# Second-layer expert gating: gate shares spread over partitions through DRAM broadcast loads instead of selection matmuls, with the multiply split between two engines

A Trainium2 kernel in Tile, reviewed for correctness before it was run.

## The reference

~~~python
import numpy as np
import jax
import jax.numpy as jnp
def _softmax(x, axis=-1):
    return jax.nn.softmax(x, axis=axis)
def _gelu(x):
    return jax.nn.gelu(x, approximate=True)
def _silu(x):
    return jax.nn.silu(x)
def _sigmoid(x):
    return jax.nn.sigmoid(x)
def _layernorm(x, axis=-1, eps=1e-05):
    m = jnp.mean(x, axis=axis, keepdims=True)
    v = jnp.var(x, axis=axis, keepdims=True)
    return (x - m) / jnp.sqrt(v + eps)
def _scatter_add(tgt, idx, src, axis=0):
    return tgt.at[idx].add(src)
def _segment_sum(src, seg, n):
    return jax.ops.segment_sum(src, seg, n)
kernel_name = 'mk_xattn_ffn_d2_seqx_r8_ca89b7'
def setup_inputs(seed: int=0):
    np.random.seed(seed)
    _w = jnp.asarray
    def _rec_inputs():
        import jax
        import jax.numpy as jnp
        _rk = jax.random.key(seed)
        x = 7.22e-05 + 1 * jax.random.normal(jax.random.fold_in(_rk, 1), (64, 128, 128), jnp.float32)
        _lenS = 128 - jax.random.randint(jax.random.fold_in(_rk, 7), (64,), 0, max(1, 128 // 4) + 1, jnp.int32)
        _lenS2 = 120 - jax.random.randint(jax.random.fold_in(_rk, 8), (64,), 0, max(1, 120 // 4) + 1, jnp.int32)
        fside_BxSxS_0 = 4.13588e-05 + 0.999923 * jax.random.normal(jax.random.fold_in(_rk, 11), (64, 128, 128), jnp.float32)
        _ctx_1024P = jax.random.normal(jax.random.fold_in(_rk, 12), (64, 16, 128), jnp.float32)
        _ctx_1024c = jax.random.dirichlet(jax.random.fold_in(_rk, 512), 0.3 * jnp.ones((16,), jnp.float32), (64, 120))
        _ctx_1024t = jnp.einsum('bsk,bkd->bsd', _ctx_1024c, _ctx_1024P)
        _ctx_1024t = _ctx_1024t * jax.lax.rsqrt(jnp.mean(jnp.square(_ctx_1024t)) + 1e-12) * 0.953939
        ctx_1024 = -0.000761806 + 0.999296 * (_ctx_1024t + 0.3 * jax.random.normal(jax.random.fold_in(_rk, 612), (64, 120, 128), jnp.float32))
        return (x, fside_BxSxS_0, ctx_1024)
    x, fside_BxSxS_0, ctx_1024 = _rec_inputs()
    def _L0_xattn_setup():
        import jax, jax.numpy as jnp
        import numpy as np
        DIM = 128
        HEADS = 16
        HEAD_DIM = DIM // HEADS
        B, N1, N2, SLOTS = (8, 128, 128, 64)
        key = jax.random.key(seed)
        ks = jax.random.split(key, 12)
        s = 1.0 / np.sqrt(DIM)
        return {'x1': jax.random.normal(ks[0], (B, N1, DIM), dtype=jnp.float32), 'x2': jax.random.normal(ks[1], (B, N2, DIM), dtype=jnp.float32), 'memory_k': jax.random.normal(ks[2], (B, SLOTS, DIM), dtype=jnp.float32), 'memory_v': jax.random.normal(ks[3], (B, SLOTS, DIM), dtype=jnp.float32), 'Wq': jax.random.normal(ks[4], (DIM, DIM), dtype=jnp.float32) * s, 'bq': jnp.zeros((DIM,), dtype=jnp.float32), 'Wk': jax.random.normal(ks[5], (DIM, DIM), dtype=jnp.float32) * s, 'bk': jnp.zeros((DIM,), dtype=jnp.float32), 'Wv': jax.random.normal(ks[6], (DIM, DIM), dtype=jnp.float32) * s, 'bv': jnp.zeros((DIM,), dtype=jnp.float32), 'Wp': jax.random.normal(ks[7], (DIM, DIM), dtype=jnp.float32) * s, 'bp': jnp.zeros((DIM,), dtype=jnp.float32)}
    _L0_xattn_all = _L0_xattn_setup()
    _L0_xattn_in = {k: v for k, v in _L0_xattn_all.items() if k in ('Wq', 'bq', 'Wk', 'bk', 'Wv', 'bv', 'Wp', 'bp')}
    del _L0_xattn_all
    def _L0_ffn_setup():
        import jax, jax.numpy as jnp
        import numpy as np
        TOP_K = 2
        key = jax.random.key(seed)
        k1, k2, k3, k4 = jax.random.split(key, 4)
        B, S, H, F, E = (2, 256, 128, 352, 8)
        hidden_states = jax.random.normal(k1, (B, S, H), dtype=jnp.float32)
        wqkv = jax.random.normal(k2, (3 * E, H), dtype=jnp.float32) * 0.02
        w1 = jax.random.normal(k3, (E, 2 * F, H), dtype=jnp.float32) * 0.02
        w2 = jax.random.normal(k4, (E, H, F), dtype=jnp.float32) * 0.02
        return {'hidden_states': hidden_states, 'wqkv': wqkv, 'w1': w1, 'w2': w2}
    _L0_ffn_all = _L0_ffn_setup()
    _L0_ffn_in = {k: v for k, v in _L0_ffn_all.items() if k in ('wqkv', 'w1', 'w2')}
    del _L0_ffn_all
    def _L1_xattn_setup():
        import jax, jax.numpy as jnp
        import numpy as np
        D_MODEL = 128
        NUM_HEADS = 16
        def _split_heads(x, num_heads):
            B, S, D = x.shape
            return x.reshape(B, S, num_heads, D // num_heads).transpose(0, 2, 1, 3)
        key = jax.random.key(seed)
        ks = jax.random.split(key, 11)
        B, S, D = (2, 256, D_MODEL)
        s = 1.0 / np.sqrt(D)
        return {'queries': jax.random.normal(ks[0], (B, S, D), jnp.float32), 'keys': jax.random.normal(ks[1], (B, S, D), jnp.float32), 'values': jax.random.normal(ks[2], (B, S, D), jnp.float32), 'W_q': jax.random.normal(ks[3], (D, D), jnp.float32) * s, 'b_q': jnp.zeros((D,), jnp.float32), 'W_k': jax.random.normal(ks[4], (D, D), jnp.float32) * s, 'b_k': jnp.zeros((D,), jnp.float32), 'W_v': jax.random.normal(ks[5], (D, D), jnp.float32) * s, 'b_v': jnp.zeros((D,), jnp.float32), 'W_o': jax.random.normal(ks[6], (D, D), jnp.float32) * s, 'b_o': jnp.zeros((D,), jnp.float32)}
    _L1_xattn_all = _L1_xattn_setup()
    _L1_xattn_in = {k: v for k, v in _L1_xattn_all.items() if k in ('W_q', 'b_q', 'W_k', 'b_k', 'W_v', 'b_v', 'W_o', 'b_o')}
    del _L1_xattn_all
    def _L1_ffn_setup():
        import jax, jax.numpy as jnp
        import numpy as np
        E = 8
        K = 2
        R = 64
        ALPHA = 128.0
        SCALING = ALPHA / R
        key = jax.random.key(seed)
        k0, k1, k2, k3 = jax.random.split(key, 4)
        B, S, D = (4, 512, 128)
        x = jax.random.normal(k0, (B, S, D), jnp.float32)
        Wg = jax.random.normal(k1, (E, D), jnp.float32) * 0.02
        bg = jnp.zeros((E,), jnp.float32)
        W1 = jax.random.normal(k2, (E, R, D), jnp.float32) * (1.0 / np.sqrt(D))
        W2 = jax.random.normal(k3, (E, D, R), jnp.float32) * 0.02
        return {'x': x, 'Wg': Wg, 'bg': bg, 'W1': W1, 'W2': W2}
    _L1_ffn_all = _L1_ffn_setup()
    _L1_ffn_in = {k: v for k, v in _L1_ffn_all.items() if k in ('Wg', 'bg', 'W1', 'W2')}
    del _L1_ffn_all
    return {'x': x, 'fside_BxSxS_0': fside_BxSxS_0, 'ctx_1024': ctx_1024, 'L0_xattn_Wq': _L0_xattn_in['Wq'], 'L0_xattn_bq': _L0_xattn_in['bq'], 'L0_xattn_Wk': _L0_xattn_in['Wk'], 'L0_xattn_bk': _L0_xattn_in['bk'], 'L0_xattn_Wv': _L0_xattn_in['Wv'], 'L0_xattn_bv': _L0_xattn_in['bv'], 'L0_xattn_Wp': _L0_xattn_in['Wp'], 'L0_xattn_bp': _L0_xattn_in['bp'], 'L0_ffn_wqkv': _L0_ffn_in['wqkv'], 'L0_ffn_w1': _L0_ffn_in['w1'], 'L0_ffn_w2': _L0_ffn_in['w2'], 'L1_xattn_W_q': _L1_xattn_in['W_q'], 'L1_xattn_b_q': _L1_xattn_in['b_q'], 'L1_xattn_W_k': _L1_xattn_in['W_k'], 'L1_xattn_b_k': _L1_xattn_in['b_k'], 'L1_xattn_W_v': _L1_xattn_in['W_v'], 'L1_xattn_b_v': _L1_xattn_in['b_v'], 'L1_xattn_W_o': _L1_xattn_in['W_o'], 'L1_xattn_b_o': _L1_xattn_in['b_o'], 'L1_ffn_Wg': _L1_ffn_in['Wg'], 'L1_ffn_bg': _L1_ffn_in['bg'], 'L1_ffn_W1': _L1_ffn_in['W1'], 'L1_ffn_W2': _L1_ffn_in['W2']}
def reference(x, fside_BxSxS_0, ctx_1024, L0_xattn_Wq, L0_xattn_bq, L0_xattn_Wk, L0_xattn_bk, L0_xattn_Wv, L0_xattn_bv, L0_xattn_Wp, L0_xattn_bp, L0_ffn_wqkv, L0_ffn_w1, L0_ffn_w2, L1_xattn_W_q, L1_xattn_b_q, L1_xattn_W_k, L1_xattn_b_k, L1_xattn_W_v, L1_xattn_b_v, L1_xattn_W_o, L1_xattn_b_o, L1_ffn_Wg, L1_ffn_bg, L1_ffn_W1, L1_ffn_W2):
    import jax
    import jax.numpy as jnp
    def _L0_xattn_ref(x1, x2, memory_k, memory_v, Wq, bq, Wk, bk, Wv, bv, Wp, bp):
        import jax, jax.numpy as jnp
        import numpy as np
        DIM = 128
        HEADS = 16
        HEAD_DIM = DIM // HEADS
        B, N1, N2, SLOTS = (8, 128, 128, 64)
        Bn, Nq, C = x1.shape
        H, D = (HEADS, HEAD_DIM)
        scale = D ** (-0.5)
        q = (x1 @ Wq + bq).reshape(Bn, Nq, H, D).transpose(0, 2, 1, 3)
        k = x2 @ Wk + bk
        v = x2 @ Wv + bv
        k = jnp.concatenate([k, memory_k], axis=1)
        v = jnp.concatenate([v, memory_v], axis=1)
        Nkv = k.shape[1]
        k = k.reshape(Bn, Nkv, H, D).transpose(0, 2, 1, 3)
        v = v.reshape(Bn, Nkv, H, D).transpose(0, 2, 1, 3)
        attn = jnp.einsum('bhqd,bhkd->bhqk', q, k) * scale
        attn = jax.nn.softmax(attn, axis=-1)
        out = jnp.einsum('bhqk,bhkd->bhqd', attn, v)
        out = out.transpose(0, 2, 1, 3).reshape(Bn, Nq, C)
        return out @ Wp + bp
    def _L0_ffn_ref(hidden_states, wqkv, w1, w2):
        import jax, jax.numpy as jnp
        import numpy as np
        TOP_K = 2
        b, s, h = hidden_states.shape
        E = w1.shape[0]
        mixed = hidden_states @ wqkv.T
        q, k, v = jnp.split(mixed, 3, axis=-1)
        q = q.astype(jnp.float32)
        k = k.astype(jnp.float32)
        v = v.astype(jnp.float32)
        attn = jax.nn.softmax(q[..., :, None] * k[..., None, :], axis=-1)
        logits = jnp.einsum('bsej,bsj->bse', attn, v).reshape(-1, E)
        top_logits, idx = jax.lax.top_k(logits, TOP_K)
        scores = jax.nn.softmax(top_logits.astype(jnp.float32), axis=-1).astype(hidden_states.dtype)
        N = b * s
        x = hidden_states.reshape(N, h)
        token_ids = jnp.repeat(jnp.arange(N), TOP_K)
        expert_ids = idx.reshape(-1)
        x_rep = x[token_ids]
        out = jnp.zeros_like(x_rep)
        for e in range(E):
            h1 = x_rep @ w1[e].T
            a, g = jnp.split(h1, 2, axis=-1)
            he = jax.nn.silu(a) * g @ w2[e].T
            out = out + jnp.where((expert_ids == e)[:, None], he, jnp.zeros((), out.dtype))
        out = out * scores.reshape(-1, 1)
        combined = out.reshape(N, TOP_K, h).sum(axis=1)
        return combined.reshape(b, s, h)
    def _L1_xattn_ref(queries, keys, values, W_q, b_q, W_k, b_k, W_v, b_v, W_o, b_o):
        import jax, jax.numpy as jnp
        import numpy as np
        D_MODEL = 128
        NUM_HEADS = 16
        def _split_heads(x, num_heads):
            B, S, D = x.shape
            return x.reshape(B, S, num_heads, D // num_heads).transpose(0, 2, 1, 3)
        H = NUM_HEADS
        Q = _split_heads(queries @ W_q.T + b_q, H)
        K = _split_heads(keys @ W_k.T + b_k, H)
        V = _split_heads(values @ W_v.T + b_v, H)
        d = Q.shape[-1]
        scores = jnp.einsum('bhqd,bhkd->bhqk', Q, K) / jnp.sqrt(jnp.asarray(d, Q.dtype))
        attn = jax.nn.softmax(scores, axis=-1)
        out = jnp.einsum('bhqk,bhkd->bhqd', attn, V)
        B, _, S, _ = out.shape
        out = out.transpose(0, 2, 1, 3).reshape(B, S, -1)
        return out @ W_o.T + b_o
    def _L1_ffn_ref(x, Wg, bg, W1, W2):
        import jax, jax.numpy as jnp
        import numpy as np
        E = 8
        K = 2
        R = 64
        ALPHA = 128.0
        SCALING = ALPHA / R
        orig_shape = x.shape
        D = orig_shape[-1]
        xf = x.reshape(-1, D)
        logits = xf @ Wg.T + bg
        top_gates, top_idx = jax.lax.top_k(logits, K)
        top_gates = jax.nn.softmax(top_gates, axis=-1)
        h = jax.nn.gelu(jnp.einsum('nd,erd->enr', xf, W1), approximate=False)
        eout = SCALING * jnp.einsum('enr,edr->ned', h, W2)
        sel = jnp.take_along_axis(eout, top_idx[:, :, None], axis=1)
        out = jnp.sum(top_gates[:, :, None] * sel, axis=1)
        return out.reshape(orig_shape)
    x = x + _L0_xattn_ref(_layernorm(x, axis=-1), fside_BxSxS_0, ctx_1024, ctx_1024, L0_xattn_Wq, L0_xattn_bq, L0_xattn_Wk, L0_xattn_bk, L0_xattn_Wv, L0_xattn_bv, L0_xattn_Wp, L0_xattn_bp)
    x = x + _L0_ffn_ref(_layernorm(x, axis=-1), L0_ffn_wqkv, L0_ffn_w1, L0_ffn_w2)
    x = x + _L1_xattn_ref(_layernorm(x, axis=-1), ctx_1024, ctx_1024, L1_xattn_W_q, L1_xattn_b_q, L1_xattn_W_k, L1_xattn_b_k, L1_xattn_W_v, L1_xattn_b_v, L1_xattn_W_o, L1_xattn_b_o)
    x = x + _L1_ffn_ref(_layernorm(x, axis=-1), L1_ffn_Wg, L1_ffn_bg, L1_ffn_W1, L1_ffn_W2)
    return x
_drawn_inputs = setup_inputs
def setup_inputs(seed=0):
    import zlib
    import numpy as np
    out = dict(_drawn_inputs(seed))
    spreads = {'L0_xattn_bq': (0.0, 0.282),
     'L0_xattn_bk': (0.0, 0.433),
     'L0_xattn_bv': (0.0, 0.1),
     'L0_xattn_bp': (0.0, 0.1),
     'L1_xattn_b_q': (0.0, 0.324),
     'L1_xattn_b_k': (0.0, 0.8),
     'L1_xattn_b_v': (0.0, 0.1),
     'L1_xattn_b_o': (0.0, 0.1),
     'L1_ffn_bg': (0.0, 0.1)}
    factors = {'L0_ffn_wqkv': 6.669, 'L0_ffn_w1': 6.176, 'L0_ffn_w2': 5.792}
    for name, (base, spread) in spreads.items():
        noise = np.random.default_rng([zlib.crc32(name.encode()), seed]).standard_normal(out[name].shape)
        drawn = base * np.exp(spread * noise) if base else spread * noise
        out[name] = jnp.asarray(drawn.astype(out[name].dtype))
    for name, factor in factors.items():
        out[name] = (out[name] * factor).astype(out[name].dtype)
    return out
~~~

## The kernel before

This version passed the check below.

Parts that the change does not touch are left out, as marked.

~~~python
from contextlib import ExitStack
import concourse.bass as bass
import concourse.tile as tile
from concourse import mybir
from concourse.masks import make_identity
from concourse._compat import with_exitstack
F32 = mybir.dt.float32
I32 = mybir.dt.int32
AF = mybir.ActivationFunctionType
ALU = mybir.AluOpType
AX = mybir.AxisListType
PSUM = bass.MemoryType.PSUM
ET = mybir.EngineType
ORDERED = {ET.PE, ET.Activation, ET.DVE, ET.Pool}
B = 64
GB = 4
NG = B // GB
S = 128
D = 128
H = 16
HD = 8
NV = 2
NS = 4
KF = 128
KC = 120
E = 8
ROW = D + E
F = 352
NF = 3
TT = 256
CAP = B * S + TT
NTL = (2 * B * S + E * (TT - 1)) // TT
GA = 10
NA = (2 * GA * GB * S - E * (TT - 1)) // TT
R = 64
EPS = 1e-5
SCALE = HD ** -0.5
BIG = 3.0e38
@with_exitstack
def transformer_kernel(ctx, tc, a, out):
    nc = tc.nc
    const = ctx.enter_context(tc.tile_pool(name="const", bufs=1))
    resid = ctx.enter_context(tc.tile_pool(name="resid", bufs=1))
    xg = []
    for g in range(NG):
        t = resid.tile([S, GB, D], F32, name=f"x_{g}", tag=f"x_{g}")
# ... lines 47 to 54 left out
    ident = const.tile([128, 128], F32, name="ident")
    make_identity(nc, ident)
    power = const.tile([128, 1], F32, name="power")
    nc.vector.memset(power, -0.5)
    def load_const(name, shape, src):
        t = const.tile(shape, F32, name=f"c_{name}", tag=f"c_{name}")
# ... lines 61 to 73 left out
    stat = ctx.enter_context(tc.tile_pool(name="stat", bufs=4))
    rows = ctx.enter_context(tc.tile_pool(name="rows", bufs=2))
    class Norm:
        def __init__(self, n):
            self.mv = const.tile([S, B, 2], F32, name=f"mv_{n}", tag=f"mv_{n}")
            self.rstd = const.tile([S, B], F32, name=f"rstd_{n}", tag=f"rstd_{n}")
            self.n = n
            self.halves = {}
        def stats(self, b):
            if self.n < 2:
                if b % GB == 0:
                    self.halves[b // GB] = stat.tile(
# ... lines 86 to 89 left out
            st = stat.tile([S, 6], F32, name="st", tag="st")
            nc.vector.bn_stats(st, xg[b // GB][:, b % GB, :])
            nc.vector.bn_aggr(self.mv[:, b, :], st)
        def alone(self, b0, b1, xn):
            for b in range(b0, b1):
                st = stat.tile([S, 6], F32, name="st", tag="st")
# ... lines 96 to 105 left out
        def put_together(self, g):
# ... lines 107 to 109 left out
            d = stat.tile([S, 2, GB], F32, name="d", tag="d")
# ... lines 111 to 131 left out
        def normed(self, g, pool=rows, bufs=2, width=D, xn=None, js=range(GB)):
            if xn is None:
                xn = pool.tile([S, GB, width], F32, name="xn", tag="xn", bufs=bufs)
# ... lines 135 to 146 left out
    keep = ctx.enter_context(tc.tile_pool(name="keep", bufs=1))
    K2, VS, NM = [], [], []
    for s in range(2):
        k = keep.tile([128, NV, GB, KF + KC], F32, name=f"k2_{s}", tag=f"k2_{s}")
        K2.append(k)
        v = keep.tile([KF, GB, H // 2, 2, 32], F32, name=f"v_{s}", tag=f"v_{s}")
        VS.append([v])
        m = keep.tile([S, 2, 128], F32, name=f"nm_{s}", tag=f"nm_{s}")
# ... lines 155 to 185 left out
    def attention(layer, w, norm, first, aside):
# ... lines 187 to 190 left out
        with ExitStack() as es:
            work = es.enter_context(tc.tile_pool(name=f"work{layer}", bufs=2))
            banks = es.enter_context(tc.tile_pool(name=f"banks{layer}", bufs=8, space=PSUM))
            k2 = [t[:, :, :, :nk] for t in K2]
            vs = [[cv[0][:n0]] for cv in VS]
            if first:
                for s in range(2):
                    v = work.tile([128, GB, H // 2, 2, 32], F32, name="vc", tag="vc")
# ... lines 199 to 202 left out
            def loads(g):
                n = KF if first else KC
                t = work.tile([D, GB, n], F32, name="kvT", tag="kvT")
# ... lines 206 to 221 left out
            def mtile():
                return banks.tile([128, 512], F32, name="bank", tag="bank")
            def prep_x(g):
                xnT = work.tile([D, GB * S], F32, name="xnT", tag="xnT", bufs=1)
                norm.turned(normed.pop(g), mtile(), xnT)
                xnTs[g] = xnT
                q4s[g] = work.tile([128, GB, NS, S], F32, name="q4", tag="q4", bufs=3 if first else 2)
                if not first:
                    qfs[g] = work.tile([128, GB, S], F32, name="qf", tag="qf")
# ... lines 231 to 249 left out
            def prep_heads(g):
                k4s[g] = work.tile([128, NS, GB, KC], F32, name="k4", tag="k4")
# ... lines 252 to 257 left out
            def prep_batch(j):
                if j == 0:
                    xnT = work.tile([D, GB * S], F32, name="xnT", tag="xnT", bufs=1)
                    xnTs[0] = xnT
                    q4s[0] = work.tile([128, GB, NS, S], F32, name="q4", tag="q4", bufs=3)
# ... lines 263 to 384 left out
            def values(b, v):
# ... lines 386 to 390 left out
                for i in range(2):
                    for c, (_, n) in enumerate(chunks):
                        for ra in range(4):
                            nc.tensor.matmul(
                                pav[32 * ra : 32 * ra + 32, v * S : (v + 1) * S],
                                lhsT=vs[g % 2][c][:, j, 4 * v + ra, i, :],
# ... lines 397 to 399 left out
            def out1(b):
                ov = rows.tile([128, NV * S], F32, name="ov", tag="ov")
                nc.scalar.copy(ov, pavs.pop(b)[:, : NV * S])
                ots[b] = ov
            def out2(b):
                ov = ots.pop(b)
                pt = mtile()
                for v in range(NV):
                    nc.tensor.transpose(pt[:, v * 128 : (v + 1) * 128], ov[:, v * S : (v + 1) * S], ident)
                pt = pt[:, : NV * 128].rearrange("q (h w) -> q h w", w=16)
                rs = stat.tile([S, H], F32, name="rs", tag="rs")
                aside.probe = rs[0:1, 0:1]
                nc.vector.reciprocal(rs, pt[:, :, HD])
                o = rows.tile([S, H, HD], F32, name="o", tag="o")
                nc.vector.tensor_tensor(
                    o, pt[:, :, 0:HD], rs.unsqueeze(2).to_broadcast([S, H, HD]), ALU.mult
                )
                pts[b] = o
            def out3(b):
                pt = mtile()
                nc.tensor.transpose(pt[:, :S], pts.pop(b).rearrange("q h d -> q (h d)"), ident)
                oT = rows.tile([D, S], F32, name="oT", tag="oT")
                nc.scalar.copy(oT, pt[:, :S])
                oTs[b] = oT
            def out4(b):
                po = mtile()
                nc.tensor.matmul(po[:, :D], lhsT=oTs.pop(b), rhs=w["wo"], start=True, stop=True)
                pos_[b] = po
            def out5(b):
# ... lines 429 to 435 left out
            def biased(g):
                nc.gpsimd.tensor_tensor(
                    xg[g], xg[g], w["bo"].unsqueeze(1).to_broadcast([S, GB, D]), ALU.add
                )
            if first:
# ... lines 441 to 450 left out
            else:
                ps_[0] = work.tile([128, nc_, 4, 512], F32, name="p", tag="p")
# ... lines 453 to 460 left out
            for it in range(B + 5):
# ... lines 462 to 466 left out
                def rounds(*which):
                    ba = it if it < B else None
                    bc = it - 2 if 0 <= it - 2 < B else None
                    for r in which:
                        if ba is not None or bc is not None:
# ... lines 472 to 474 left out
                if 2 <= it <= B + 1 and it - 2 not in ps_:
                    ps_[it - 2] = work.tile([128, nc_, 4, 512], F32, name="p", tag="p")
# ... lines 477 to 480 left out
                if first:
# ... lines 482 to 496 left out
                    aside.end(it, work, mtile)
                else:
                    on(3, *vals)
                    rounds(0, 1)
# ... lines 501 to 517 left out
    QM = 2 * GB
    order = const.tile([128, E], F32, name="order")
    for e in range(E):
        nc.vector.memset(order[:, e : e + 1], float(E - e))
    class Router:
        def __init__(self, pool, layer, norm, nlog, wr, logits, chosen, xnT_of, parts, when=(8, 9)):
            self.rp = pool
            self.norm, self.nlog, self.wr = norm, nlog, wr
            self.when, self.layer = when, layer
# ... lines 527 to 542 left out
        def sent(self):
            while self.last or min(self.due[:2]) < 1 << 30:
                if self.last:
                    self.last.pop(0)(self.probe)
                yield self.t + (2 if self.t < 2 * B else 1)
        def front(self):
            for q, gs in enumerate(self.parts):
                for u, g in enumerate(gs):
# ... lines 551 to 558 left out
                    if u == 0:
                        self.lg[q] = self.rp.tile([S, QM, 3 * E], F32, name="lg", tag="lg", bufs=2)[
# ... lines 561 to 565 left out
                    for j in range(GB):
                        nc.tensor.matmul(
                            pl[:, j * self.nlog : (j + 1) * self.nlog],
                            lhsT=xnT[:, j * S : (j + 1) * S], rhs=self.wr, start=True, stop=True,
                        )
                    nc.vector.tensor_copy(
# ... lines 572 to 585 left out
        def tl(self, name, n, w=E):
            return self.rp.tile([S, QM, w], F32, name=name, tag=name)[:, :n, :]
        def best(self, lg, n, l):
            tl = self.tl
            def wide(x):
                return x.to_broadcast([S, n, E])
            order_b = order.unsqueeze(1).to_broadcast([S, n, E])
            def first_at(l, m, name):
                eq = tl("eq", n)
# ... lines 595 to 615 left out
            nc.vector.tensor_tensor(e2, m2, m1, ALU.subtract)
            nc.scalar.activation(e2, e2, AF.Exp)
            yield 0
            l += [one1, one2, e2]
# ... lines 620 to 625 left out
    def logits0(rt, mix, n, l):
        shape = [S, n, E, E]
        q = mix[:, :, 0:E].unsqueeze(3).to_broadcast(shape)
        k = mix[:, :, E : 2 * E].unsqueeze(2).to_broadcast(shape)
        v = mix[:, :, 2 * E : 3 * E].unsqueeze(2).to_broadcast(shape)
        p = rt.rp.tile([S, QM, E, E], F32, name="pp", tag="pp")[:, :n]
        r1, r2 = rt.tl("r1", n), rt.tl("r2", n)
        nc.gpsimd.tensor_tensor(p, q, k, ALU.mult)
        yield 0
        nc.vector.tensor_reduce(r1, p, AX.X, ALU.max)
        nc.gpsimd.tensor_tensor(p, p, r1.unsqueeze(3).to_broadcast(shape), ALU.subtract)
        yield 0
        nc.scalar.activation(p, p, AF.Exp)
        yield 0
        nc.vector.tensor_reduce(r1, p, AX.X, ALU.add)
        nc.gpsimd.tensor_tensor(p, p, v, ALU.mult)
        yield 0
        nc.vector.tensor_reduce(r2, p, AX.X, ALU.add)
        yield 0
        nc.vector.reciprocal(r1, r1)
        nc.vector.tensor_tensor(r2, r2, r1, ALU.mult)
        l.append(r2)
    def logits1(rt, lg, n, l):
        nc.vector.tensor_tensor(lg, lg, bg.unsqueeze(1).to_broadcast([S, n, E]), ALU.add)
        l.append(lg)
        yield 0
    hbm = ctx.enter_context(tc.tile_pool(name="hbm", bufs=1, space=bass.MemoryType.DRAM))
    xs = hbm.tile([E * CAP, ROW], F32, name="xs", tag="xs")
    ys = hbm.tile([NTL * TT, D], F32, name="ys", tag="ys")
    place = ctx.enter_context(tc.tile_pool(name="place", bufs=1))
    at = place.tile([S, B, 2], I32, name="at", tag="at")
    posns = place.tile([S, 2, B], F32, name="posns", tag="posns")
    chosen = place.tile([S, 2, B, E], F32, name="chosen", tag="chosen")
    spacer = place.tile([1, 1], F32, name="spacer", tag="spacer")
    zero = place.tile([S, 2, ROW], F32, name="zero", tag="zero")
    nc.vector.memset(zero, 0.0)
    filled = []
    DEEP = 4
    scatters, spare = [], []
    def scatter(probe, j, k, xn):
        if probe is None:
            nc.gpsimd.memset(spacer, 0.0)
        else:
            nc.gpsimd.tensor_copy(spacer, probe)
        s = nc.gpsimd.indirect_dma_start(
            xs, bass.IndirectOffsetOnAxis(at[:, j, k : k + 1], 0), xn, None
        )
        if scatters:
            tc.declare_no_dep(
                s.ins, group="scatters", keep=[scatters[-DEEP].ins] if len(scatters) >= DEEP else [],
                reason="rows of their own",
            )
        tc.add_to_no_dep_group("scatters", s.ins)
        scatters.append(s)
    def dispatch(rt, q0, n, made, one1, one2, e2):
        m = rt.tl("m", n)
        nc.vector.tensor_tensor(m, one1, one2, ALU.add)
        two = [rt.tl(f"share{k}", n) for k in range(2)]
        for k, (one, share) in enumerate(zip((one1, one2), rt.shares(e2, n))):
            nc.gpsimd.tensor_copy(chosen[:, k, q0 : q0 + n, :], one)
            nc.gpsimd.tensor_tensor(two[k], one, share.to_broadcast([S, n, E]), ALU.mult)
        for u, xn in enumerate(made):
            part = slice(u * GB, u * GB + GB)
            nc.gpsimd.tensor_tensor(xn[:, :, D:], two[0][:, part, :], two[1][:, part, :], ALU.add)
        yield 0
        pm = rt.mtile()[:, : 2 * n * E].rearrange("p (u q e) -> p u q e", u=2, e=E)
        for u, w in enumerate((upper, ones)):
            nc.tensor.matmul(
                pm[:, u].rearrange("p q e -> p (q e)"), lhsT=w, rhs=m.rearrange("p q e -> p (q e)"),
                start=True, stop=True,
            )
        counts = rt.rp.tile([S, 2, E, QM], F32, name="counts", tag="counts")[:, :, :, :n]
        nc.vector.tensor_copy(counts, pm.rearrange("p u q e -> p u e q"))
        yield 0
        sums = rt.rp.tile([S, 1 + E * QM], F32, name="sums", tag="sums")[:, : 1 + E * n]
        nc.vector.memset(sums[:, 0:1], 0.0)
        flat = rt.rp.tile([S, E * QM], F32, name="flat", tag="flat")[:, : E * n]
# ... lines 703 to 708 left out
        start = rt.rp.tile([S, E], F32, name="start", tag="start")
        nc.vector.tensor_tensor(start, filled[-1] if filled else first_row, low[:, :, 0], ALU.subtract)
        after = place.tile([S, E], F32, name=f"filled_{q0}", tag=f"filled_{q0}")
        nc.vector.tensor_tensor(after, start, high[:, :, n - 1], ALU.add)
        filled.append(after)
        yield 0
        row = rt.rp.tile([S, E, QM], F32, name="row", tag="row")[:, :, :n]
        nc.vector.tensor_tensor(row, low, counts[:, 0], ALU.add)
        nc.vector.tensor_tensor(row, row, start.unsqueeze(2).to_broadcast([S, E, n]), ALU.add)
        yield 0
        for k, one in enumerate((one1, one2)):
# ... lines 720 to 725 left out
    rp = ctx.enter_context(tc.tile_pool(name="route", bufs=1))
    until_tiles = ctx.enter_context(ExitStack())
    lists_ = until_tiles.enter_context(tc.tile_pool(name="lists", bufs=1))
    back = place.tile([S, B, 2], I32, name="back", tag="back")
    def small(name, shape, dt=F32):
        return lists_.tile(shape, dt, name=name, tag=name)
    TILES = {}
    U = CAP // TT
    ROUND = 1.5 * 2**23
    row_number = lists_.tile([128, 1], F32, name="row_number", tag="row_number")
# ... lines 736 to 740 left out
    def tiles_before(top, name, more):
# ... lines 742 to 747 left out
        nc.vector.tensor_tensor(
            used, count.unsqueeze(2).to_broadcast(shape), steps256.unsqueeze(1).to_broadcast(shape),
            ALU.is_gt,
        )
# ... lines 752 to 758 left out
    def tile_list(name, n, begin, off):
# ... lines 760 to 764 left out
        nc.vector.tensor_tensor(
            ge, t.unsqueeze(2).to_broadcast(shape),
            begin[0:1, :E].unsqueeze(1).to_broadcast(shape), ALU.is_ge,
        )
        nc.vector.tensor_reduce(te, ge, AX.X, ALU.add)
        yield
        nc.vector.tensor_scalar(te, te, 1.0, None, ALU.subtract)
        nc.vector.tensor_tensor(ge, ge, off[0:1, :].unsqueeze(1).to_broadcast(shape), ALU.mult)
        yield
        nc.vector.tensor_reduce(tr, ge, AX.X, ALU.max)
# ... lines 775 to 786 left out
    def tile_list_by_number(s, n):
        shape = [S, U, E]
        u = steps256.unsqueeze(2).to_broadcast(shape)
        one, at_ = small("one", shape), small("used", [S, E, U])
        one_, at_ = (t.rearrange("p a b -> p (a b)") for t in (one, at_))
# ... lines 792 to 794 left out
        nc.vector.tensor_scalar(n256, n, float(TT), None, ALU.mult)
        nc.vector.tensor_tensor(one, u, s256.unsqueeze(1).to_broadcast(shape), ALU.is_ge)
        yield
        nc.vector.tensor_tensor(at, n256.unsqueeze(1).to_broadcast(shape), u, ALU.is_gt)
        nc.vector.tensor_tensor(one, one, at, ALU.mult)
        yield
# ... lines 801 to 807 left out
        yield
        nc.vector.tensor_tensor(one, at, order.unsqueeze(1).to_broadcast(shape), ALU.mult)
        nc.vector.tensor_reduce(te, one_, AX.X, ALU.add)
        yield
# ... lines 812 to 821 left out
    def lists():
# ... lines 823 to 833 left out
        top = filled[-1]
        nt = tiles_before(top, "b", True)
        yield
        in_a, cut = small("in_a", [S, E]), small("cut", [S, 1 + E])
# ... lines 838 to 848 left out
        for k in range(2):
            got, pos = [], posns[:, k]
            for n, col in enumerate((first, move, order)):
                yield
                prod, by = small("prod", wide), small(f"by_{n}", [S, B])
                nc.vector.tensor_tensor(prod, chosen[:, k], col.unsqueeze(1).to_broadcast(wide), ALU.mult)
                yield
                nc.vector.tensor_reduce(by, prod, AX.X, ALU.add)
# ... lines 857 to 866 left out
            nc.vector.tensor_tensor(
                prod, order.unsqueeze(1).to_broadcast(wide), o.unsqueeze(2).to_broadcast(wide), ALU.is_gt
            )
            yield
            nc.vector.tensor_tensor(prod, prod, u.unsqueeze(2).to_broadcast(wide), ALU.add)
            nc.vector.tensor_tensor(prod, prod, in_a.unsqueeze(1).to_broadcast(wide), ALU.max)
            yield
            nc.vector.tensor_tensor(prod, prod, nt.unsqueeze(1).to_broadcast(wide), ALU.min)
            nc.vector.tensor_reduce(u, prod, AX.X, ALU.add)
            yield
# ... lines 877 to 884 left out
    SLOTS = 5
    READY = []
    def tile_stage(work, mtile):
# ... lines 888 to 890 left out
        def slot(t):
            if t % SLOTS < 3:
                s = work.tile([128, GB, NS, S], F32, name="q4", tag="q4", bufs=3)
                return s.rearrange("p b s q -> p (b s q)")
            s = work.tile([128, GB, H // 2, 2, 32], F32, name="vc", tag="vc")
            return s.rearrange("p b h i w -> p (b h i w)")
        def fetch(t):
            te_i, tr_i = TILES["a" if t < NA else "b"]
            u = (slice(0, 1), slice(t, t + 1)) if t < NA else (slice(t - NA, t - NA + 1), slice(0, 1))
            e = value(te_i[u], E - 1)
            r = value(tr_i[u], E * CAP - TT)
# ... lines 902 to 905 left out
            xT_of[t] = s[:, n + 2 * TT : n + 3 * TT]
            share = s[:, n + 3 * TT : n + 3 * TT + 2].rearrange("p (h d) -> p h d", h=2)
            first_ = scatters[: 2 * GA * GB]
            assert len(first_) == 2 * GA * GB
            for dst, src in ((x, xs[bass.ds(r, TT), :D]), (share, xs[bass.ds(r, TT), bass.ds(e + D, 1)])):
                f = nc.sync.dma_start(dst, src.rearrange("(h p) d -> p h d", p=S))
                if t < NA:
                    tc.declare_no_dep(
# ... lines 914 to 917 left out
                if dst is x:
                    nc.sync.dma_start(
                        w.rearrange("p c f -> p (c f)"),
                        a["w12"][bass.ds(e, 1)].rearrange("e p f -> p (e f)"),
                    )
            w_of[t], x_of[t], share_of[t], y_of[t] = w, x, share, y
        def zeros(e):
            r = value(TILES["top"][:, e : e + 1], E * CAP - TT)
            z = nc.sync.dma_start(xs[bass.ds(r, TT)].rearrange("(h p) d -> p h d", p=S), zero)
            tc.declare_no_dep(z.ins, group="scatters", reason="rows of no token")
            tc.add_to_no_dep_group("scatters", z.ins)
        def turn(t):
            x = x_of.pop(t)
            pt = mtile()[:, :TT]
            for h in range(2):
                nc.tensor.transpose(pt[:, h * S : (h + 1) * S], x[:, h, :], ident)
            nc.scalar.copy(xT_of[t], pt)
        def hidden(t):
            w, xT = w_of[t], xT_of.pop(t)
            p = work.tile([128, 2, 4, 512], F32, name="p", tag="p").rearrange("p c a n -> p (c a n)")
            hT = p[:, : NF * TT].rearrange("p (c t) -> p c t", c=NF)
            for c in range(NF):
                ph = mtile().rearrange("p (u t) -> p u t", u=2)
                for u in range(2):
                    nc.tensor.matmul(
                        ph[:, u, :], lhsT=w[:, c, u * 128 : (u + 1) * 128], rhs=xT, start=True, stop=True
                    )
                sa = p[:, (NF + c) * TT : (NF + c + 1) * TT]
                nc.scalar.activation(sa, ph[:, 0, :], AF.Silu)
                nc.vector.tensor_tensor(hT[:, c, :], sa, ph[:, 1, :], ALU.mult)
            hT_of[t] = hT
        def project(t):
            w, hT = w_of.pop(t), hT_of.pop(t)
            po = mtile()[:, : 2 * D].rearrange("p (h d) -> p h d", h=2)
            for h in range(2):
                for c in range(NF):
                    nc.tensor.matmul(
                        po[:, h, :], lhsT=hT[:, c, h * S : (h + 1) * S], rhs=w[:, c, 256:],
                        start=(c == 0), stop=(c == NF - 1),
                    )
            y, share = y_of.pop(t), share_of.pop(t)
            for h in range(2):
                nc.vector.tensor_scalar(y[:, h, :], po[:, h, :], share[:, h, :], None, ALU.mult)
            w = nc.sync.dma_start(ys[t * TT : (t + 1) * TT].rearrange("(h p) d -> p h d", p=S), y)
            if "reads" in groups:
                tc.declare_no_dep(w.ins, group="reads", reason="other tiles")
# ... lines 964 to 967 left out
        def first_results(t):
# ... lines 969 to 971 left out
            if step == 0:
                y = work.tile([D, GB, KF], F32, name="kvT", tag="kvT")
# ... lines 974 to 999 left out
            elif step == 4 and u % 2:
                g = u // 2
                nc.gpsimd.tensor_tensor(
                    xg[g], xg[g], l1["bo"].unsqueeze(1).to_broadcast([S, GB, D]), ALU.add
                )
        def between(t):
# ... lines 1006 to 1009 left out
            elif zeros_left and "top" in TILES:
                zeros(zeros_left.pop(0))
            for _ in range(2 if "b" in TILES else 1):
                next(aside0.steps, None)
            if t == NA + E:
# ... lines 1015 to 1017 left out
            if t == NA:
                kvT = work.tile([D, GB, KF], F32, name="kvT", tag="kvT")
                kvT = kvT.rearrange("d b k -> d (b k)")[:, : GB * KC]
                kvT = kvT.rearrange("d (b k) -> d b k", b=GB)
                nc.sync.dma_start(kvT, a["ctxT"][:, 0:GB, :])
                probes[0] = kvT
            if t == NA + 4:
# ... lines 1025 to 1049 left out
    class Ahead:
        def ahead(self, it):
            for b in range(*((4, 8), (8, 12), (12, 13), (13, 14))[it] if it < 4 else (it + 10, it + 11)):
                if b < B:
                    self.lead(b)
    class Aside0(Ahead):
# ... lines 1056 to 1059 left out
        def xnT_of(self, g):
            return self.router.rp.tile([D, GB * S], F32, name="xnT", tag="xnT", bufs=1)
# ... lines 1062 to 1065 left out
        def begin(self):
            self.xn = rows.tile([S, GB, D], F32, name="xn", tag="xn", bufs=2)
# ... lines 1068 to 1076 left out
        def end(self, it, work, mtile):
            for t in range(2 * (it - GB), 2 * (it - GB) + 2):
                if 0 <= t < NTL:
                    nc.sync.dma_start(
                        ys[t * TT : (t + 1) * TT].rearrange("(h p) d -> p h d", p=S), zero[:, :, :D]
                    )
# ... lines 1083 to 1089 left out
    wr0 = const.tile([D, 3 * E], F32, name="c_wqkvT", tag="c_wqkvT")
    aside0 = Aside0()
    steps = attention(0, l0, norms[0], True, aside0)
    next(steps)
    l0.update(attention_weights("a0_", ("wq", "bq")))
    hmask = load_const("hmask", [128, NS], a["hmask"])
    next(steps)
    l0.update(attention_weights("a0_", ("wv", "bv")))
    smask = load_const("smask", [128, NV], a["smask"])
    load_x(1)
    next(steps)
    l0.update(attention_weights("a0_", ("wo", "bo")))
    for g in range(2, 4):
        load_x(g)
    nc.sync.dma_start(wr0, a["wqkvT"])
    upper = load_const("upper", [128, 128], a["upper"])
    ones = load_const("ones", [128, 128], a["ones"])
    first_row = load_row("first_row", E)
    spare.append(
        nc.sync.dma_start(xs[E * CAP - TT :].rearrange("(h p) d -> p h d", p=S), zero)
    )
    aside0.begin()
    zeros_and_ones(VS[1][0])
    next(steps)
    begin.close()
    for g in range(4, NG):
        load_x(g)
    l1 = attention_weights("a1_", ("wq", "wk", "wv", "wo", "bq", "bqf", "bk", "bv", "bo"))
    wr1 = load_const("wgT", [D, E], a["wgT"])
    bg = load_row("bg", E)
    lw1 = load_const("lw1T", [D, E * R], a["lw1T"])
    nc.sync.dma_start(row_number, a["row_number"])
    steps256 = load_row("steps256", CAP // TT)
    tiles = load_const("tiles", [1, NA], a["tiles"])
    select = load_const("select", [128, 4, 128], a["select"])
    lw2 = load_const("lw2T", [128, 4, D], a["lw2T"].rearrange("(c p) d -> p c d", p=128))
    with tc.manual_schedule(engines=ORDERED):
        for _ in range(B - 2):
            next(steps)
    with tc.manual_schedule(engines=ORDERED | {ET.SP}):
        for _ in steps:
            pass
    until_tiles.close()
    class Aside1:
        def __init__(self, pool):
            self.pool, self.got, self.b = pool, {}, 2 * GB
            self.xnTs, self.gates, self.ready = {}, [], []
            for k in range(2):
                t = pool.tile([S, QM, 32], F32, name=f"gates_{k}", tag=f"gates_{k}")
                nc.gpsimd.memset(t, 0.0)
                self.gates.append(t)
            parts = [(2 * k, 2 * k + 1) for k in range(GA // 2)] + [(g,) for g in range(GA, NG)]
            self.router = Router(
                rp, 1, norms[3], E, wr1, logits1, self.weigh, self.xnT_of, parts, (8.5, 9.5)
            )
            self.work = self.experts()
        def fetch(self, n):
            for b in range(self.b, min(self.b + n, B)):
                if b % 2 == 0:
                    self.got[b // 2] = self.pool.tile([S, 2, 2, D], F32, name="yb", tag="yb", bufs=4)
# ... lines 1150 to 1167 left out
        def ahead(self, it):
            for b in ((), (8,), (9,), (10,), (11,), ())[it] if it < 6 else (it + 6,):
                if b < B:
                    self.lead(b)
        def fetch_for(self, it):
            self.fetch(2 if it == 0 else 1)
        def xnT_of(self, g):
            self.xnTs[g] = self.pool.tile([D, GB * S], F32, name="xnT", tag="xnT", bufs=3)
            return self.xnTs[g]
        def weigh(self, rt, q0, n, made, one1, one2, e2):
            t = self.gates[0]
            self.gates.reverse()
            for one, s in zip((one1, one2), rt.shares(e2, n, 2.0)):
                nc.vector.tensor_tensor(one, one, s.to_broadcast([S, n, E]), ALU.mult)
            nc.vector.tensor_tensor(t[:, :n, :E], one1, one2, ALU.add)
            for u in range(n // GB):
                self.ready.append((q0 // GB + u, t[:, u * GB : u * GB + GB, :]))
            yield 0
        def experts(self):
            for g in range(NG):
                while not self.ready:
                    yield
                of, gates = self.ready.pop(0)
                assert of == g
                pt = self.mtile()[:, :S]
                nc.tensor.transpose(pt, gates.rearrange("p b e -> p (b e)"), ident)
                gT = self.pool.tile([128, S], F32, name="gT", tag="gT", bufs=1)
                nc.scalar.copy(gT, pt)
                xnT = self.xnTs.pop(g)
                hT = self.pool.tile([128, 4, GB * S], F32, name="h1", tag="h1", bufs=1)
                for c in range(4):
                    ph = self.mtile()
                    nc.tensor.matmul(
                        ph, lhsT=lw1[:, c * 128 : (c + 1) * 128], rhs=xnT, start=True, stop=True
                    )
                    nc.scalar.activation(hT[:, c, :], ph, AF.Gelu)
                yield
                pg = [self.mtile().rearrange("p (c t) -> p c t", c=4) for _ in range(GB)]
                for c in range(4):
                    for j in range(GB):
                        r = slice(32 * j, 32 * j + 32)
                        nc.tensor.matmul(
                            pg[j][:, c, :], lhsT=select[r, c, :], rhs=gT[r, :], start=True, stop=True
                        )
                for j in range(GB):
                    h = hT[:, :, j * S : (j + 1) * S]
                    nc.vector.tensor_tensor(h, h, pg[j], ALU.mult)
                yield
                for j0 in range(0, GB, 2):
                    po = self.mtile()[:, : 2 * D].rearrange("p (j d) -> p j d", j=2)
                    for j in range(2):
                        for c in range(4):
                            nc.tensor.matmul(
                                po[:, j, :], lhsT=hT[:, c, (j0 + j) * S : (j0 + j + 1) * S],
                                rhs=lw2[:, c, :], start=(c == 0), stop=(c == 3),
                            )
                    x = xg[g][:, j0 : j0 + 2, :]
                    nc.vector.tensor_tensor(x, x, po, ALU.add)
                    if j0:
                        nc.sync.dma_start(
                            out[g * GB : (g + 1) * GB].rearrange("b p d -> p b d"), xg[g]
                        )
                    yield
        def call(self, it, mtile):
            self.router.call(None, mtile)
        def piece(self, mtile):
            self.mtile = mtile
            next(self.work, None)
# ... lines 1236 to 1240 left out
    with ExitStack() as es:
        aside1 = Aside1(es.enter_context(tc.tile_pool(name="yb", bufs=1)))
# ... lines 1243 to 1245 left out
def _laid_out(inp):
    import numpy as np
    A = {k: np.asarray(v) for k, v in inp.items()}
    def moved(w):
        w = w.reshape(-1, NV, 4, 2 * HD)[:, ::-1]
        return w.transpose(0, 2, 1, 3).reshape(-1, D)
    heads = np.arange(D).reshape(4, NV, 2, HD)
    hm, km, sm = (np.zeros((D, n), np.float32) for n in (NS, NV, NV))
    for v in range(NV):
        km[heads[:, 1 - v].ravel(), v] = 1.0
        sm[np.arange(4) * 32 + 16 * v, v] = 1.0
        for i in range(2):
            hm[heads[:, 1 - v, i].ravel(), 2 * v + i] = 1.0
# ... lines 1259 to 1261 left out
    o["ctxT"] = c.transpose(2, 0, 1)
    k = moved(c.reshape(B * KC, D)).reshape(B, KC, 1, D)
    o["ctx_k"] = np.where(km.T > 0, k, sm.T).transpose(3, 2, 0, 1)
    v = np.zeros((B, KC, H // 2, 2, 32), np.float32)
    for i in range(2):
        v[:, :, :, i, 16 * i : 16 * i + HD] = c.reshape(B, KC, H // 2, 2, HD)[:, :, :, i]
        v[:, :, :, i, 16 * i + HD] = 1.0
    o["ctx_v"] = v.reshape(B, KC, H * 32).transpose(1, 0, 2)
    o["hmask"], o["kmask"], o["smask"] = hm, km, sm
    for p, l, names, tr in (
        ("a0_", "L0_xattn_", ("Wq", "bq", "Wk", "bk", "Wv", "bv", "Wp", "bp"), False),
        ("a1_", "L1_xattn_", ("W_q", "b_q", "W_k", "b_k", "W_v", "b_v", "W_o", "b_o"), True),
    ):
        wq, bq, wk, bk, wv, bv, wo, bo = (A[l + n] for n in names)
        if tr:
            wq, wk, wv, wo = wq.T, wk.T, wv.T, wo.T
        o[p + "wq"], o[p + "wk"] = moved(wq), moved(wk)
        o[p + "bq"] = np.where(hm > 0, moved(bq).T, np.float32(0.0))
        if tr:
            o[p + "bqf"] = moved(bq).T
        o[p + "bk"] = np.where(km > 0, moved(bk).T, sm)
        o[p + "wv"], o[p + "bv"] = wv, bv
        o[p + "wo"], o[p + "bo"] = wo, bo
    o["wqkvT"] = A["L0_ffn_wqkv"].T
    w1 = np.zeros((E, D, 2, NF * 128), np.float32)
    w1[..., :F] = A["L0_ffn_w1"].reshape(E, 2, F, D).transpose(0, 3, 1, 2)
    w2 = np.zeros((E, NF * 128, D), np.float32)
    w2[:, :F] = A["L0_ffn_w2"].transpose(0, 2, 1)
    w12 = np.concatenate(
        [w1.reshape(E, D, 2, NF, 128).transpose(0, 1, 3, 2, 4).reshape(E, D, NF, 256),
         w2.reshape(E, NF, 128, D).transpose(0, 2, 1, 3)], axis=3,
    )
    o["w12"] = w12.reshape(E, D, NF * 384)
    o["upper"] = np.triu(np.ones((128, 128), np.float32), 1)
    o["ones"] = np.ones((128, 128), np.float32)
    o["steps256"] = np.arange(CAP // TT, dtype=np.float32) * TT
    t = np.zeros((4, 32, 4, 2, 64), np.float32)
    for e in range(E):
        t[:, e, e // 2, e % 2, :] = 1.0
    o["select"] = t.reshape(128, 4, 128)
    o["tiles"] = np.arange(NA, dtype=np.float32).reshape(1, -1)
    o["row_number"] = np.arange(1, 129, dtype=np.float32).reshape(-1, 1)
    o["first_row"] = np.arange(E, dtype=np.float32) * CAP
    o["wgT"] = A["L1_ffn_Wg"].T
    o["bg"] = A["L1_ffn_bg"]
    o["lw1T"] = A["L1_ffn_W1"].transpose(2, 0, 1).reshape(D, E * R)
    o["lw2T"] = A["L1_ffn_W2"].transpose(0, 2, 1).reshape(E * R, D)
    return {k: np.ascontiguousarray(v) for k, v in o.items()}
def kernel(**inputs):
    import concourse.bacc as _bacc
    from concourse.bass_utils import run_bass_kernel_spmd as _run
    nc = _bacc.Bacc("TRN2", target_bir_lowering=False, num_devices=1)
    arrays, args = {}, {}
    for name, v in _laid_out(inputs).items():
        arrays[f"in_{name}"] = v
        args[name] = nc.dram_tensor(
            f"in_{name}", v.shape, mybir.dt.from_np(v.dtype), kind="ExternalInput"
        ).ap()
    out = nc.dram_tensor("out_x", (B, S, D), F32, kind="ExternalOutput").ap()
    with tile.TileContext(nc) as tc:
        transformer_kernel(tc, args, out)
# ... lines 1323 to 1325 left out
~~~

## The change

The final expert layer must multiply each hidden unit by its token's gate for that unit's expert. Instead of 16 selection matmuls into four PSUM banks per group, the transposed gates are stored to a small DRAM tile and loaded back with broadcast source patterns, so that the `share` tile has the layout of `hT`. This frees TensorE time, PSUM banks and the `select` constant, and lets GpSimd take half of the multiplies because both operands are now in SBUF. A one-element Exp after the Gelus brings the Exp table back before the attention needs it.

~~~diff
--- before.py
+++ after.py
@@ -651,8 +651,9 @@
         yield 0
     hbm = ctx.enter_context(tc.tile_pool(name="hbm", bufs=1, space=bass.MemoryType.DRAM))
     xs = hbm.tile([E * CAP, ROW], F32, name="xs", tag="xs")
     ys = hbm.tile([NTL * TT, D], F32, name="ys", tag="ys")
+    shares_ = [hbm.tile([128, S], F32, name=f"shares_{k}", tag=f"shares_{k}") for k in range(2)]
     place = ctx.enter_context(tc.tile_pool(name="place", bufs=1))
     at = place.tile([S, B, 2], I32, name="at", tag="at")
     posns = place.tile([S, 2, B], F32, name="posns", tag="posns")
     chosen = place.tile([S, 2, B, E], F32, name="chosen", tag="chosen")
@@ -1120,9 +1121,10 @@
     lw1 = load_const("lw1T", [D, E * R], a["lw1T"])
     nc.sync.dma_start(row_number, a["row_number"])
     steps256 = load_row("steps256", CAP // TT)
     tiles = load_const("tiles", [1, NA], a["tiles"])
-    select = load_const("select", [128, 4, 128], a["select"])
+    again = const.tile([1, 1], F32, name="again", tag="again")
+    nc.vector.memset(again, 0.0)
     lw2 = load_const("lw2T", [128, 4, D], a["lw2T"].rearrange("(c p) d -> p c d", p=128))
     with tc.manual_schedule(engines=ORDERED):
         for _ in range(B - 2):
             next(steps)
@@ -1190,29 +1192,34 @@
                 of, gates = self.ready.pop(0)
                 assert of == g
                 pt = self.mtile()[:, :S]
                 nc.tensor.transpose(pt, gates.rearrange("p b e -> p (b e)"), ident)
-                gT = self.pool.tile([128, S], F32, name="gT", tag="gT", bufs=1)
+                share = self.pool.tile([128, 4, GB * S], F32, name="share", tag="share", bufs=1)
+                gT = share[:, 3, :S]
                 nc.scalar.copy(gT, pt)
+                there = shares_[g % 2]
+                nc.sync.dma_start(there, gT)
+                for i in range(2):
+                    for c in range(4):
+                        nc.sync.dma_start(
+                            share[64 * i : 64 * i + 64, c, :].rearrange("p (j t) -> p j t", j=GB),
+                            there.rearrange("(j e) t -> e j t", e=32)[2 * c + i]
+                            .unsqueeze(0).to_broadcast([64, GB, S]),
+                        )
                 xnT = self.xnTs.pop(g)
                 hT = self.pool.tile([128, 4, GB * S], F32, name="h1", tag="h1", bufs=1)
                 for c in range(4):
                     ph = self.mtile()
                     nc.tensor.matmul(
                         ph, lhsT=lw1[:, c * 128 : (c + 1) * 128], rhs=xnT, start=True, stop=True
                     )
                     nc.scalar.activation(hT[:, c, :], ph, AF.Gelu)
+                nc.scalar.activation(again, again, AF.Exp)
                 yield
-                pg = [self.mtile().rearrange("p (c t) -> p c t", c=4) for _ in range(GB)]
                 for c in range(4):
-                    for j in range(GB):
-                        r = slice(32 * j, 32 * j + 32)
-                        nc.tensor.matmul(
-                            pg[j][:, c, :], lhsT=select[r, c, :], rhs=gT[r, :], start=True, stop=True
-                        )
-                for j in range(GB):
-                    h = hT[:, :, j * S : (j + 1) * S]
-                    nc.vector.tensor_tensor(h, h, pg[j], ALU.mult)
+                    (nc.gpsimd if c < 2 else nc.vector).tensor_tensor(
+                        hT[:, c, :], hT[:, c, :], share[:, c, :], ALU.mult
+                    )
                 yield
                 for j0 in range(0, GB, 2):
                     po = self.mtile()[:, : 2 * D].rearrange("p (j d) -> p j d", j=2)
                     for j in range(2):
@@ -1294,12 +1301,8 @@
     o["w12"] = w12.reshape(E, D, NF * 384)
     o["upper"] = np.triu(np.ones((128, 128), np.float32), 1)
     o["ones"] = np.ones((128, 128), np.float32)
     o["steps256"] = np.arange(CAP // TT, dtype=np.float32) * TT
-    t = np.zeros((4, 32, 4, 2, 64), np.float32)
-    for e in range(E):
-        t[:, e, e // 2, e % 2, :] = 1.0
-    o["select"] = t.reshape(128, 4, 128)
     o["tiles"] = np.arange(NA, dtype=np.float32).reshape(1, -1)
     o["row_number"] = np.arange(1, 129, dtype=np.float32).reshape(-1, 1)
     o["first_row"] = np.arange(E, dtype=np.float32) * CAP
     o["wgT"] = A["L1_ffn_Wg"].T
~~~

## The check

The check is the build for the chip, then a run in the instruction-level simulator with its race detector on. The run must end, and the outputs must be finite and agree with the reference within bounds. The ways it can end:

A. it passes
B. a data race: two accesses to the same memory (SBUF, PSUM or DRAM) that nothing orders, a PSUM bank conflict among them
C. a semaphore race: a wait that different increments can meet, or an increment or clear that is not ordered with a wait and can change what the wait sees
D. deadlock or hang: instructions wait on each other for ever, whether the build finds the cycle, the simulator stops, or the run times out
E. NaN or inf turns up in an output or on the way
F. wrong values: finite, but they differ from the reference by more than the check allows
G. a read of memory that was never written or still holds another tile's data, or an access out of bounds
H. the build refuses the kernel: no space, an operand or instruction that the hardware rules do not allow, or a check of the builder such as low-precision accumulation
I. the chip stops the program with an error

## The review, before the run

**Layout of the broadcast.** `gates` is `[S, GB, 32]`, so row `32*j + e` of the transpose is expert e of batch j. The old `select` had a one at `t[:, e, e // 2, e % 2, :]`, which puts expert `2c+i` on partitions 64i to 64i+63 of chunk c. The new source, `there.rearrange("(j e) t -> e j t", e=32)[2 * c + i]`, picks the same rows as `[GB, S]`. Its columns `(j t)` match `hT[:, c, :]`. The eight loads cover both halves of all four chunks, 128 × 4 × 512 elements, so nothing in `share` stays unwritten. Safe.

**The alias `gT = share[:, 3, :S]`.** ScalarE writes it and the store to `there` reads it. The c = 3 loads then overwrite it. Each load reads `there`, so it waits for the store's completion, and by then `gT` has been read. Safe.

**DRAM reuse.** `shares_[g % 2]` is a pool tile, so its accesses are tracked. The store for g+2 waits for group g's eight loads. No `declare_no_dep` in the shown code names these DMAs. Safe.

**Slot of `share`, bufs=1.** Its first write is `nc.scalar.copy(gT, pt)`. The previous holder's last readers are the four multiplies, written one generator step after its loads and before the next group begins. They depend on SP loads and Gelus that also stand earlier in the code. No cycle.

**The multiplies.** GpSimd takes c = 0, 1 and VectorE takes c = 2, 3. Their slices of `hT` are disjoint, both operands are SBUF fp32, and no GpSimd operand is in PSUM. The `po` matmuls read `hT` under tracked dependencies. Safe.

**PSUM.** Four live `pg` banks per group disappear, so pressure on the eight `bank` slots falls.

**SBUF space.** `share` costs 8 KiB per partition. The old `gT` (0.5 KiB) and `select` (2 KiB) go, for about 5.5 KiB net in the second attention phase. A rough sum of visible tiles comes near 200 KiB against the roughly 208 KiB that the Trainium skill's SBUF page gives as usable. The omitted lines prevent an exact count, so a refusal stays possible. Layer 0's `work` and `lists` pools are closed by then.

**The table-warming activation.** This deserves the least trust. `again` is set once, by `nc.vector.memset(again, 0.0)`, before the loop. `nc.scalar.activation(again, again, AF.Exp)` then runs in place once per group, with input and output the same element. Nothing resets it, so it iterates the exponential:

- g = 0: exp(0) = 1
- g = 1: exp(1) = 2.718
- g = 2: exp(2.718) = 15.15
- g = 3: exp(15.15) ≈ 3.81e6
- g = 4: exp(3.81e6) overflows fp32, whose limit is an argument near 88.7

`for g in range(NG)` makes 16 trips, so the fifth produces +inf, and each later trip maps inf to inf. The Trainium skill's ScalarE page says that exp of +Inf is +Inf; no clamp pulls the value back. The default scale is one and the bias zero, so nothing damps the recurrence.

`again` feeds nothing except itself, so `out` would stay finite and right. The verdict depends on whether the simulator stops at a non-finite intermediate value. The older code suggests that it does guard intermediates: padding rows of `xs` are zeroed as "rows of no token" although their results seem never to be gathered. That would matter little if only `out` were checked, although a ban on unwritten reads could also explain it.

**Numerics otherwise.** The gate is now copied exactly, where it used to pass through a one-hot matmul, so the multiply's result should agree.

Chances: A 24%, B 3%, C 1%, D 3%, E 57%, F 2%, G 2%, H 7%, I 1%.

Forecast: E

## The result

The version produced NaN or inf.

~~~text
NonfiniteError: dt.float32@again_277_set:[[1, 1], [1, 1]]_acted has 1 nonfinite elements, 100%
~~~

## The repair

A later version passed the same check. Against the failing version:

~~~diff
--- before.py
+++ after.py
@@ -1116,19 +1116,19 @@
     for g in range(4, NG):
         load_x(g)
     l1 = attention_weights("a1_", ("wq", "wk", "wv", "wo", "bq", "bqf", "bk", "bv", "bo"))
     wr1 = load_const("wgT", [D, E], a["wgT"])
     bg = load_row("bg", E)
     lw1 = load_const("lw1T", [D, E * R], a["lw1T"])
     nc.sync.dma_start(row_number, a["row_number"])
     steps256 = load_row("steps256", CAP // TT)
     tiles = load_const("tiles", [1, NA], a["tiles"])
-    again = const.tile([1, 1], F32, name="again", tag="again")
+    again = const.tile([1, 2], F32, name="again", tag="again")
     nc.vector.memset(again, 0.0)
     lw2 = load_const("lw2T", [128, 4, D], a["lw2T"].rearrange("(c p) d -> p c d", p=128))
     with tc.manual_schedule(engines=ORDERED):
         for _ in range(B - 2):
             next(steps)
     with tc.manual_schedule(engines=ORDERED | {ET.SP}):
         for _ in steps:
             pass
     until_tiles.close()
@@ -1207,19 +1207,19 @@
                         )
                 xnT = self.xnTs.pop(g)
                 hT = self.pool.tile([128, 4, GB * S], F32, name="h1", tag="h1", bufs=1)
                 for c in range(4):
                     ph = self.mtile()
                     nc.tensor.matmul(
                         ph, lhsT=lw1[:, c * 128 : (c + 1) * 128], rhs=xnT, start=True, stop=True
                     )
                     nc.scalar.activation(hT[:, c, :], ph, AF.Gelu)
-                nc.scalar.activation(again, again, AF.Exp)
+                nc.scalar.activation(again[:, 1:2], again[:, 0:1], AF.Exp)
                 yield
                 for c in range(4):
                     (nc.gpsimd if c < 2 else nc.vector).tensor_tensor(
                         hT[:, c, :], hT[:, c, :], share[:, c, :], ALU.mult
                     )
                 yield
                 for j0 in range(0, GB, 2):
                     po = self.mtile()[:, : 2 * D].rearrange("p (j d) -> p j d", j=2)
                     for j in range(2):
~~~

## Which parts matter

Each of these was run through the same check:

- only the part of the repair at lines 1125 to 1125 (from `again = const.tile([1, 1], F32, name="again", tag="again")`) of the failing version: produced NaN or inf, as before
- only the part of the repair at lines 1216 to 1216 (from `nc.scalar.activation(again, again, AF.Exp)`) of the failing version: was refused by the build ("IndexError: slice (Some(1), Some(2), None) for dimension 1 is out of range [0, 1] for [1, 1] /   line 1251, in transformer_kernel: for _ in attention(1, l1, norms[2], False, aside1): /   line 501, in attention: aside.piece(mtile)")

## Why

The fault is the table-warming activation, which uses one element as both its input and its output. The tile is `again = const.tile([1, 1], F32, name="again", tag="again")`, and it is set once, before any group, by `nc.vector.memset(again, 0.0)`. Inside `for g in range(NG)`, every trip then runs `nc.scalar.activation(again, again, AF.Exp)`. No line shown writes `again` in between, so each trip takes the exponential of the previous trip's result.

`NG = B // GB` is 64 // 4, so there are 16 trips. Counted from the memset, the values are:

- trip 1: exp(0) = 1
- trip 2: exp(1) ≈ 2.718
- trip 3: exp(2.718) ≈ 15.15
- trip 4: exp(15.15) ≈ 3.81e6
- trip 5: exp(3.81e6), far beyond fp32, whose exponential overflows near an argument of 88.7

The tool names this very tile: `again_277_set:[[1, 1], [1, 1]]_acted has 1 nonfinite elements, 100%`. One element out of one fits a `[1, 1]` tile. The message gives no trip number, so the fifth trip rests on the arithmetic.

The value reaches no result. Nothing shown reads `again` except the activation itself. The check stopped at an intermediate value, not at `out_x`.

The repair's working line is `nc.scalar.activation(again[:, 1:2], again[:, 0:1], AF.Exp)`. It reads column 0, which only the memset writes, and stores into column 1, which nothing reads. Each trip computes exp(0) = 1 and the recurrence is gone. The activation still runs an Exp on ScalarE, so it still asks for the Exp table at that point. This removes the cause; it does not hide a bad value from the check.

The other line, `again = const.tile([1, 2], F32, name="again", tag="again")`, only makes room for the second column. The unchanged memset covers both columns.

The runs of the parts agree:

- The wider tile alone still produced NaN or inf. The unsliced in-place activation then iterates both elements.
- The sliced activation alone was refused by the build with `IndexError: slice (Some(1), Some(2), None) for dimension 1 is out of range [0, 1] for [1, 1]`. There is no column 1 in a `[1, 1]` tile.

Both lines are therefore needed together: one breaks the recurrence and the other makes that line legal.

The rest of the change has nothing to do with the failure. The DRAM tiles `shares_`, the broadcast loads into `share`, the alias `gT = share[:, 3, :S]` and the split of the multiply between GpSimd and VectorE are the same in the version that later passed.

The evidence does not settle whether the value was inf or NaN, since the message says only nonfinite. It also does not show whether warming the table saves any time.

## On a chip

By the code, this value would not spoil the output on a chip, because `again` feeds only itself and is never stored to `out`. What the chip's Exp gives for so large a finite argument was not run; the Trainium skill's ScalarE page (ScalarE: Activation LUTs) gives +Inf for an input of +Inf and also describes a stage that clamps out-of-range inputs. On the evidence shown, the objection is the checker's; no chip run is shown.

## The review in hindsight

The forecast was right. The deciding step was to read the in-place activation as a recurrence, "Nothing resets it, so it iterates the exponential", and to carry it through with numbers against the 16 trips of `for g in range(NG)`.

Two supports were weaker than they looked. The claim "no clamp pulls the value back" was stated flatly, yet the same ScalarE page lists "clamp out-of-range inputs to ±max" in the Profile stage. The page's result for an input of +Inf does not cover a large finite input. The tool message shows that the simulator's value became nonfinite; the page alone did not.

The argument that the check guards intermediates leaned on the zeroed padding rows of `xs`, and the review itself offered another explanation for them. Better support was available in the stated outcomes, which count NaN or inf "in an output or on the way". That would have justified more than 57% for E and less than 24% for a pass.

## What to carry to other kernels

An activation run only for its side effect, such as bringing an activation table back, still computes a value. When it works in place inside a loop, write out that value trip by trip: exp iterated from 0 leaves fp32 on the fifth trip. Give such an instruction an initialised input that nothing overwrites and a separate output, and check that the value it computes is finite. A check that watches intermediate values can fail a kernel on a number that no output uses.
